# A change to a kernel

A Trainium2 kernel in raw Bass. Each change is traced through the code before it is run; then its result is given, and at the end why.

## The inputs

The reference program's inputs, by name, type and shape:

~~~text
x: float32 [2, 256, 512]
ctx_4096: float32 [2, 512, 512]
L0_attn_norm_w: float32 [512]
L0_attn_in_proj_w: float32 [18560, 512]
L0_attn_conv_w: float32 [10240, 4]
L0_attn_conv_b: float32 [10240]
L0_attn_dt_bias: float32 [128]
L0_attn_A_log: float32 [128]
L0_attn_Dp: float32 [128]
L0_attn_gnorm_w: float32 [8192]
L0_attn_out_proj_w: float32 [512, 8192]
L0_xattn_x1_scale: float32 [1]
L0_xattn_x1_zp: float32 [1]
L0_xattn_x2_scale: float32 [1]
L0_xattn_x2_zp: float32 [1]
L0_ffn_up: float32 [16, 32, 128]
L0_ffn_down: float32 [16, 128, 32]
L0_ffn_perm: int32 [512]
~~~

## The kernel

This version passes the check below. Parts that the changes do not touch are left out, as marked.

~~~python
from contextlib import ExitStack
import concourse.bass as bass
from concourse import mybir
F32 = mybir.dt.float32
F32R = mybir.dt.float32r
BF16 = mybir.dt.bfloat16
I32 = mybir.dt.int32
ALU = mybir.AluOpType
ACT = mybir.ActivationFunctionType
P = 128
BATCH, SEQ, D = 2, 256, 512
TOK = BATCH * SEQ
TT = TOK // P
DK = D // P
GROUPS, HEADS, HD = 8, 128, 64
GH = HEADS // GROUPS
INNER = HEADS * HD
GC = INNER // GROUPS
CT = GC // P
STEPS = GROUPS * CT
TAPS = 4
PAR = TAPS + 1
NIN = 2 + 2 * CT
NCONV = 2 + CT
LEAD = 1
LEAD_CONV = 2
EARLY = 6
EPS = 1e-5
W_RING, RAW_RING = 6, 6
WO_RING, RAWO_RING = 4, 2
E_RING = 4
MASKED = -1e30
CTX = 512
FH, FD, FM = 16, 32, 128
WARM = 16
WARM_A, WARM_B = 18, 20
MAGIC = 1.5 * 2.0 ** 23
B_STEP, C_STEP = 4, 6
FIRST_STEPS = 4
FIRST_LOADED, FIRST_CAST = 14, 13
def wait(eng, sem, value):
    if isinstance(value, int) and value <= 0:
        return
    eng.wait_ge(sem, value)
def is_first(n):
    return isinstance(n, int) and n == 0
def is_last(n):
    return isinstance(n, int) and n == GROUPS - 1
def extra_of(n, t):
    if is_last(n):
        return None
    return {B_STEP: ("B", t), C_STEP: ("C", t)}.get(t)
def before(n):
    return n - 1
def step_tiles(n, t):
    if t == CT:
        return [(n, ("g", CT - 1))]
    extra = extra_of(n, t)
    back = (0, ("C0", 0)) if is_first(n) and t == 0 else (n, ("g", t - 1)) if t else (n - 1, ("g", CT - 1))
    return [(n, ("h", t))] + ([(n, extra)] if extra else []) + [back]
def following(n, t):
    if is_last(n):
        return step_tiles(n, t + 1) if t < CT else []
    return step_tiles(n, t + 1) if t + 1 < CT else step_tiles(n + 1, 0)
def prepared_at(n, t):
    return following(n, t)[-1:] if is_first(n) and t == FIRST_STEPS else following(n, t)
def after_following(n, t):
    if is_last(n):
        return step_tiles(n, t + 2) if t + 2 <= CT else []
    return step_tiles(n, t + 2) if t + 2 < CT else step_tiles(n + 1, t + 2 - CT)
def body_tiles(n):
    return [tile for t in range(CT) for _, tile in step_tiles(n, t)] + ([("g", CT)] if is_last(n) else [])
def first_stream():
    return [("B0", 0)] + body_tiles(0)
def place(n, tile):
    if tile == ("g", CT - 1):
        return (n, NIN - 2) if is_last(n) else (n + 1, 1)
    return n, body_tiles(n).index(tile)
def ring_index(n, tile):
    return 0 if tile[0] == "B0" else LEAD + place(n, tile)[1]
def tile_index(n, tile):
    return 0 if tile[0] == "B0" else NIN * place(n, tile)[0] + ring_index(n, tile)
def conv_order(n, tile):
    if tile[0] == "B0":
        return 0
    order = [x for x in body_tiles(n) if x[0] != "g"].index(tile)
    return order + (1 if is_first(n) else LEAD_CONV)
def conv_index(n, tile):
    return NCONV * n + conv_order(n, tile)
def param_slot(tile):
    return {"B": 0, "C": 1, "B0": 0, "C0": 1}.get(tile[0], 2 + tile[1])
def lagged(n, t, lag):
    return (n, t - lag) if t >= lag else (n - 1, t - lag + CT)
def decoder_layer(nc, x, ctx_in, w_in, w_dt, w_out, conv_first, conv_par, norm_w, dt_bias, a_log, d_skip,
                  gnorm, quant, up, down, perm, perm_by_part, out):
    acs_dram = nc.dram_tensor("acs_rows", [HEADS, 3, BATCH, P], F32, kind="Internal").ap()
    with ExitStack() as ctx:
        def sb(name, shape, dt=F32):
            return ctx.enter_context(nc.sbuf_tensor(name, shape, dt))
        def psum(name, shape):
            return ctx.enter_context(nc.psum_tensor(name, shape, F32))
        def sem(name):
            return ctx.enter_context(nc.semaphore(name))
# ... lines 104 to 110 left out
        wo_hi = sb("wo_hi", [P, WO_RING, D], F32R)
        wo_lo = sb("wo_lo", [P, WO_RING, D], F32R)
        hid = sb("hid", [P, 4, TOK])
        gate = sb("gate", [P, 4, TOK])
        bc = sb("bc", [P, 2, TOK])
        th = sb("th", [P, 2, TOK])
        gth = sb("gth", [P, TOK])
        hdt = sb("hdt", [P, 2, TT, P])
        gm = sb("gm", [P, 3, BATCH, P])
        e = sb("e", [P, E_RING, 2, 3, BATCH, P])
        z = sb("z", [P, 2, TOK])
        z_hi = sb("z_hi", [P, 4, TOK], F32R)
        z_lo = sb("z_lo", [P, 4, TOK], F32R)
        sq = sb("sq", [P, TOK])
        sqsum = sb("sqsum", [P, TOK])
        ident_b = sb("ident_b", [P, P], BF16)
        ident = sb("ident", [P, P])
        ones = sb("ones", [P, 1])
        conv0 = sb("conv0", [P, 2 * PAR])
# ... lines 130 to 163 left out
        negrow = sb("negrow", [1, P])
        q2 = sb("q2", [P, BATCH * DK, D], BF16)
        ps_in = psum("ps_in", [P, 2, 512])
        ps_o = psum("ps_o", [P, TT, 512])
        ps_y = psum("ps_y", [P, 512])
        ps_t = psum("ps_t", [P, 512])
        s_x = [sem(f"x_loaded{t}") for t in range(TT)]
# ... lines 171 to 173 left out
        s_rawo = [sem(f"rawo_loaded{i}") for i in range(RAWO_RING)]
        s_rows = [sem(f"rows_loaded{i}") for i in range(E_RING)]
        s_ctx = [sem(f"context_loaded{i}") for i in range(2)]
        s_hi = sem("w_hi_done")
# ... lines 178 to 183 left out
        s_taps = sem("taps_done")
        s_cth = sem("conv_tanh_done")
        s_conv = sem("conv_done")
        s_gth = sem("gate_tanh_done")
        s_gate = sem("gate_done")
        s_t = sem("turn_ready")
        s_tf = sem("turn_free")
        s_sc = sem("scores_ready")
        s_gm = sem("scores_masked")
        s_msk = sem("rows_masked")
        s_exp = sem("exp_done")
        s_ma = sem("decay_diagonal_ready")
        s_mb = sem("decay_off_ready")
        s_y = sem("y_ready")
        s_z1 = sem("y_free")
        s_z = sem("z_done")
        s_zhi = sem("z_hi_done")
        s_zlo = sem("z_lo_done")
        s_sq = sem("square_done")
# ... lines 203 to 225 left out
        s_skip = sem("skip_spread")
        s_pa = sem("prologue_scalar")
        s_pp = sem("prologue_gpsimd")
        s_acs = sem("acs_stored")
        s_dtw = sem("dt_weights_split")
        s_perm = sem("perm_loaded")
        s_pk = sem("perm_kept")
        s_iota = sem("numbers_ready")
        s_qd = sem("quant_params")
        s_cs = sem("context_scaled")
        s_cc = sem("context_rounded")
        s_q2 = sem("context_quantised")
        s_ffw = sem("ffn_loaded")
        s_tp = sem("take_put_ready")
        s_uph = sem("up_hi_done")
        s_upl = sem("up_lo_done")
        s_cq = sem("q2_sums_ready")
        s_cr = sem("q2_sums_kept")
        s_ev = sem("variance_ready")
# ... lines 245 to 293 left out
        def out_bank(t):
            return ps_o[:, t, :]
        def feature_bank(k):
            return (ps_in[:, 0, :], ps_in[:, 1, :], ps_y[:, :], ps_t[:, :])[k]
        def up_banks(i):
            return ps_o[:, 2 * (i % 2):2 * (i % 2) + 2, :]
        def w_slot(n, tile):
            return ring_index(n, tile) % W_RING
        def raw_count(n, tile):
            if tile[0] == "B0":
                return 16
            return (NIN // RAW_RING * 16) * place(n, tile)[0] + 16 * (ring_index(n, tile) // RAW_RING + 1)
        def early(n, tile):
            return tile[0] == "B0" or (is_first(place(n, tile)[0]) and ring_index(n, tile) < EARLY)
        def in_bank(n, tile):
            i = ring_index(n, tile)
            if early(n, tile) and i >= 2:
                return ps_o[:, i - 2, :]
            return ps_in[:, i % 2, :]
        def conv_dst(tile):
            if tile[0] == "h":
                return hid[:, tile[1] % 4, :]
            return bc[:, {"B": 0, "C": 1}[tile[0][0]], :]
        def conv_par_of(tile):
            return (conv0, param_slot(tile) * PAR) if tile[0] in ("B0", "C0") else (curc, param_slot(tile) * PAR)
        block = ctx.enter_context(nc.Block())
        @block.sync
        def _(sp):
            def load_in(n, tile):
                j = tile_index(n, tile)
                wait(sp, s_lo, j - RAW_RING + 1)
                sp.dma_start(raw[:, w_slot(n, tile), :], w_in[bass.ds(j, 1), :, :].rearrange("a p c -> (a p) c"))\
                  .then_inc(s_raw[w_slot(n, tile)], 16)
# ... lines 327 to 331 left out
            loads = [(nw[:, :], norm_w), (hcol[:, 0:1], dt_bias), (hcol[:, 1:2], a_log), (conv0[:, :], conv_first),
                     (d2[:, :], d_skip), (gn_in[:, :], gnorm), (convp[:, :, :], conv_par),
                     (qs[:, :], quant.partition_broadcast(P))]
            for dst, src in loads:
                sp.dma_start(dst, src).then_inc(s_par, 16)
            def load_out(m, q):
                wait(sp, s_olo, CT * m + q - RAWO_RING + 1)
                sp.dma_start(rawo[:, q % RAWO_RING, :], w_out[bass.ds(CT * m + q, 1), :, :]
                             .rearrange("a p c -> (a p) c")).then_inc(s_rawo[q % RAWO_RING], 16)
            def load_rows(m, q):
                u = CT * m + q
                wait(sp, s_y, u - E_RING + 1)
                row = acs_dram[bass.ds(2 * u, 2), :, :, :].rearrange("h k b i -> (h k b i)")
                sp.dma_start(e[:, q % E_RING, :, :, :, :].rearrange("p h k b i -> p (h k b i)"),
                             row.partition_broadcast(P)).then_inc(s_rows[q % E_RING], 16)
            def load_context(c):
                wait(sp, s_q2, c - 1)
                sp.dma_start(craw[:, c % 2, :], ctx_in[c // DK, (c % DK) * P:(c % DK + 1) * P, :])\
                  .then_inc(s_ctx[c % 2], 16)
            def store_acs():
                sp.wait_ge(s_dtv, 3)
                for k in range(3):
                    sp.dma_start(acs_dram[:, k, :, :], acs.rearrange("p (b c i) -> p c b i", b=BATCH, c=2)
                                 [:, min(k, 1), :, :]).then_inc(s_acs, 16)
            def step(n, t):
                if t + 1 < CT:
                    load_rows(n, t + 1)
                if t + 1 == CT and not is_last(n):
                    load_rows(n + 1, 0)
                for tile in after_following(n, t):
                    load_in(*tile)
                load_out(*lagged(n, t, 1))
                if is_last(n):
                    load_context(t)
            def load_first(lo, hi):
                for tile in first_stream()[lo:hi]:
                    load_in(0, tile)
# ... lines 369 to 374 left out
            load_first(11, 12)
            sp.wait_ge(s_acs, 16 * 3)
            for q in range(3):
                load_rows(0, q)
# ... lines 379 to 401 left out
        def _(pool):
# ... lines 403 to 406 left out
            pool.wait_ge(s_pp, 3)
            pool.affine_select(out=ident[:, :], in_=ident[:, :], compare_op=ALU.not_equal, fill=1.0, base=0,
                               pattern=[[-1, P]], channel_multiplier=1).then_inc(s_pp, 1)
            pool.affine_select(out=sel[:, :], in_=sel[:, :], compare_op=ALU.is_ge, fill=0.0, base=0,
                               pattern=[[1, P]], channel_multiplier=-HD).then_inc(s_pp, 1)
            pool.wait_ge(s_pp, 5)
            pool.affine_select(out=sel[:, :], in_=sel[:, :], compare_op=ALU.is_ge, fill=0.0, base=HD - 1,
                               pattern=[[-1, P]], channel_multiplier=HD).then_inc(s_pp, 1)
            pool.iota(iota_row[:, :], [[1, D]], base=0, channel_multiplier=0,
                      allow_small_or_imprecise_dtypes=True).then_inc(s_iota, 1)
            pool.iota(dcol[:, :], [[P, DK]], base=0, channel_multiplier=1,
                      allow_small_or_imprecise_dtypes=True).then_inc(s_iota, 1)
            for k, two in enumerate((slice(0, 2), slice(2, 4))):
                pool.wait_ge(s_var, 2 * k + 2)
                pool.tensor_tensor(rstds[:, :, two], rstds[:, :, two], half[:, :, two], ALU.pow).then_inc(s_rst, 1)
            pool.wait_ge(s_pa, 2)
            pool.wait_ge(s_nt, TT)
            pool.tensor_tensor(wo_lo[:, dt_slot, :], wdt_raw, wo_hi[:, dt_slot, :].bitcast(F32),
                               ALU.subtract).then_inc(s_dtw, 1)
            def split(j, slot):
                pool.wait_ge(s_hi, j + 1)
                wait(pool, s_in, j - W_RING + 1)
                pool.tensor_tensor(w_lo[:, slot, :], raw[:, slot, :], w_hi[:, slot, :].bitcast(F32),
                                   ALU.subtract).then_inc(s_lo, 1)
            def split_in(n, tile):
                split(tile_index(n, tile), w_slot(n, tile))
            def split_out(m, q):
                u = CT * m + q
                pool.wait_ge(s_ohi, u + 1)
                wait(pool, s_ou, u - WO_RING + 1)
                pool.tensor_tensor(wo_lo[:, q % WO_RING, :], rawo[:, q % RAWO_RING, :],
                                   wo_hi[:, q % WO_RING, :].bitcast(F32), ALU.subtract).then_inc(s_olo, 1)
            def rows_arrived(m, q):
                pool.wait_ge(s_rows[q % E_RING], 16 * (CT // E_RING * m + q // E_RING + 1))
            def mask_rows(m, q):
                for k in (0, 2):
                    d = e[:, q % E_RING, :, k, :, :]
                    last = pool.affine_select(out=d, in_=d, compare_op=ALU.is_ge, fill=MASKED, base=0,
                                              pattern=[[0, 2], [0, BATCH], [1, P]], channel_multiplier=-1)
                last.then_inc(s_msk, 1)
            def decays_off(m, q):
                u = CT * m + q
                pool.wait_ge(s_exp, 2 * u + 1)
                if q == 0:
                    pool.wait_ge(s_gm, 2 * m + 2)
                o = e[:, q % E_RING, :, 1, :, :].rearrange("p h b i -> p h (b i)")
                pool.tensor_tensor(o, o, gm[:, 1, :, :].rearrange("p b i -> p (b i)").unsqueeze(1)
                                   .broadcast_to([P, 2, BATCH * P]), ALU.mult).then_inc(s_mb, 1)
            def add_square(m, q):
                pool.wait_ge(s_sq, CT * m + q + 1)
                if q > 1:
                    pool.wait_ge(s_sqs, (CT - 1) * m + q - 1)
                pool.tensor_tensor(sqsum[:, :], sqsum[:, :], sq[:, :], ALU.add).then_inc(s_sqs, 1)
            def group_rms(m):
                pool.wait_ge(s_ms, m + 1)
                pool.tensor_tensor(rgrp[:, :], ssum[:, :], half[:, 0, :], ALU.pow).then_inc(s_r, 1)
            def step(n, t):
                tiles = prepared_at(n, t)
                decays_off(*lagged(n, t, 2))
                if t == 3:
                    group_rms(n - 1)
                for tile in tiles[:-1]:
                    split_in(*tile)
                rows_arrived(n, t)
                split_in(*tiles[-1])
                m, q = lagged(n, t, 3)
                if q:
                    add_square(m, q)
                mask_rows(n, t)
                split_out(*lagged(n, t, 2))
            def split_first(lo, hi):
                for tile in first_stream()[lo:hi]:
                    split_in(0, tile)
            def mask_first(q):
                rows_arrived(0, q)
                mask_rows(0, q)
            split_first(0, 7)
            split_out(0, 0)
            split_first(7, 9)
            mask_first(0)
            mask_first(1)
            decays_off(0, 0)
            split_first(9, 10)
            decays_off(0, 1)
            mask_first(2)
            mask_first(3)
            split_first(10, 12)
            split_out(0, 1)
            split_first(12, FIRST_CAST)
            for t in range(FIRST_STEPS, CT):
                step(0, t)
            with pool.Fori(1, GROUPS - 1) as n:
                for t in range(CT):
                    step(n, t)
            for t in range(CT):
# ... lines 502 to 511 left out
            group_rms(last_m)
            for k, tiles in enumerate((slice(0, 2), slice(2, 4), slice(0, 2), slice(2, 4))):
                pool.wait_ge(s_ev, k + 1)
                pool.tensor_tensor(rstd[:, tiles], rstd[:, tiles], half[:, 0, tiles], ALU.pow).then_inc(s_ep, 1)
        @block.scalar
        def _(act):
            def cast(j, slot, loaded):
                act.wait_ge(s_raw[slot], loaded)
                wait(act, s_in, j - W_RING + 1)
                act.activation(w_hi[:, slot, :], raw[:, slot, :], ACT.Copy).then_inc(s_hi, 1)
            def cast_in(n, tile):
                cast(tile_index(n, tile), w_slot(n, tile), raw_count(n, tile))
            def cast_out(m, q):
                act.wait_ge(s_rawo[q % RAWO_RING], (CT // RAWO_RING * 16) * m + 16 * (q // RAWO_RING + 1))
                wait(act, s_ou, CT * m + q - WO_RING + 1)
                act.activation(wo_hi[:, q % WO_RING, :], rawo[:, q % RAWO_RING, :], ACT.Copy).then_inc(s_ohi, 1)
            def tap0(n, tile):
                act.wait_ge(s_in, tile_index(n, tile) + 1)
                if tile == ("h", 0):
                    act.wait_ge(s_curc, n + 1)
                if tile[0] == "h":
                    wait(act, s_z1, CT * n + tile[1] - 3)
                else:
                    act.wait_ge(s_sc, 2 * n + 2)
                at = param_slot(tile) * PAR
                act.activation(conv_dst(tile), in_bank(n, tile), ACT.Identity, scale=curc[:, at + 3:at + 4],
                               bias=curc[:, at + 4:at + 5]).then_inc(s_tap0, 1)
            def tanh_of(c, order, dst):
                act.wait_ge(s_taps, c + 1)
                wait(act, s_conv, c - 1)
                act.activation(th[:, order % 2, :], dst, ACT.Tanh, scale=0.5).then_inc(s_cth, 1)
            def conv_tanh(n, tile):
                tanh_of(conv_index(n, tile), conv_order(n, tile), conv_dst(tile))
            def tap0_first(tile):
                act.wait_ge(s_in, tile_index(0, tile) + 1)
                par, at = conv_par_of(tile)
                act.activation(conv_dst(tile), in_bank(0, tile), ACT.Identity, scale=par[:, at + 3:at + 4],
                               bias=par[:, at + 4:at + 5]).then_inc(s_tap0, 1)
            def gate_tanh(m, q):
                act.wait_ge(s_in, tile_index(m, ("g", q)) + 1)
                wait(act, s_gate, CT * m + q)
                act.activation(gth[:, :], in_bank(m, ("g", q)), ACT.Tanh, scale=0.5).then_inc(s_gth, 1)
            def exps(m, q):
                u = CT * m + q
                act.wait_ge(s_msk, u + 1)
                if q == 0:
                    act.wait_ge(s_curg, 2 * m + 2)
                for late in (0, 1):
                    for hh in range(2):
                        for b in range(BATCH):
                            h = 2 * q + hh
                            a = e[:, q % E_RING, hh, 2, b, :] if late else e[:, q % E_RING, hh, 0:2, b, :]
                            last = act.activation(a, a, ACT.Exp, bias=nag[:, 2 * b + late, h:h + 1])
                    last.then_inc(s_exp, 1)
            def z_high_and_square(m, q):
                u = CT * m + q
                act.wait_ge(s_z, u + 1)
                wait(act, s_ou, u - 3)
                act.activation(z_hi[:, q % 4, :], z[:, q % 2, :], ACT.Copy,
                               scale=curs[:, CT + q:CT + q + 1]).then_inc(s_zhi, 1)
                if q == 0:
                    wait(act, s_ss, m)
                else:
                    wait(act, s_sqs, (CT - 1) * m + q - 1)
                act.activation(sqsum[:, :] if q == 0 else sq[:, :], z[:, q % 2, :], ACT.Square).then_inc(s_sq, 1)
            def context_scale(c):
                act.wait_ge(s_ctx[c % 2], 16 * (c // 2 + 1))
                act.wait_ge(s_qd, 1)
                act.activation(craw[:, c % 2, :], craw[:, c % 2, :], ACT.Relu, scale=qd[:, 1:2], bias=qs[:, 3:4])\
                   .then_inc(s_cs, 1)
            def context_keep(c):
                act.wait_ge(s_cc, c + 1)
                act.activation(q2[:, c, :], craw[:, c % 2, :], ACT.Identity, bias=offset[:, :]).then_inc(s_q2, 1)
            def dt_exp():
                act.wait_ge(s_dtv, 1)
                act.activation(sp_e, sp_a, ACT.Exp, scale=-1.0).then_inc(s_dta, 1)
            def dt_log():
                act.wait_ge(s_dtv, 2)
                act.activation(sp_l, sp_w, ACT.Ln).then_inc(s_dta, 1)
            def dt_inverse():
                act.preload_act_table(ACT.Exp)
                act.wait_ge(s_dta, 2)
                act.activation(sp_r, sp_l, ACT.Exp, scale=-1.0).then_inc(s_dta, 1)
            def step(n, t):
                tiles = prepared_at(n, t)
                extra, earlier = extra_of(n, t), extra_of(n, t - 1)
                gate_tanh(*lagged(n, t, 2))
                for tile in tiles:
                    cast_in(*tile)
                if earlier:
                    conv_tanh(n, earlier)
                cast_out(*lagged(n, t, 2))
                if is_last(n) and t >= 2:
                    context_keep(t - 2)
                if is_last(n) and t >= 1:
                    context_scale(t - 1)
                tap0(n, ("h", t))
                exps(*lagged(n, t, 1))
                conv_tanh(n, ("h", t))
                if extra:
                    tap0(n, extra)
                z_high_and_square(*lagged(n, t, 2))
            def cast_first(lo, hi):
                for tile in first_stream()[lo:hi]:
                    cast_in(0, tile)
# ... lines 617 to 676 left out
            def norm_scale(t):
                act.wait_ge(s_aff, t // 2 + 1)
                act.activation(e1[:, t, :], res[:, t, :], ACT.Relu, scale=qa[:, t:t + 1],
                               bias=qb[:, t:t + 1]).then_inc(s_x1, 1)
# ... lines 681 to 703 left out
        def _(dve):
            chain = [0]
            def step_of(ins):
                chain[0] += 1
                ins.then_inc(s_v, 1)
                dve.wait_ge(s_v, chain[0])
# ... lines 710 to 712 left out
            for k, pair in enumerate(((0, 1), (2, 3))):
# ... lines 714 to 720 left out
                dve.wait_ge(s_v, 4 * k + 4)
                dve.tensor_scalar(rstds[:, 0, two], mv[:, two, 1], EPS, None, ALU.add).then_inc(s_var, 1)
                dve.wait_ge(s_var, 2 * k + 1)
                dve.scalar_tensor_tensor(rstds[:, 1, two], rstds[:, 0, two], EPS, mv[:, two, 1], ALU.mult, ALU.add)\
# ... lines 725 to 740 left out
            def start_residual(k):
                dve.tensor_scalar(res[:, k, :], res[:, k, :], resc[:, 0, k:k + 1], resc[:, 1, k:k + 1],
                                  ALU.mult, ALU.subtract).then_inc(s_res, 1)
            def dt_abs():
                dve.wait_ge(s_dt, 1)
                step_of(dve.tensor_scalar(sp_v, ps_y[:, :], hcol[:, 0:1], None, ALU.add))
                dve.scalar_tensor_tensor(sp_a, sp_v, -1.0, sp_v, ALU.mult, ALU.max).then_inc(s_dtv, 1)
            def dt_w():
                dve.wait_ge(s_dta, 1)
                dve.tensor_scalar(sp_w, sp_e, 1.0, None, ALU.add).then_inc(s_dtv, 1)
                dve.wait_ge(s_dtv, 2)
                step_of(dve.tensor_scalar(sp_a, sp_w, -1.0, None, ALU.add))
                step_of(dve.tensor_tensor(sp_c, sp_e, sp_a, ALU.subtract))
            def dt_sum():
                dve.wait_ge(s_dta, 3)
                step_of(dve.tensor_tensor(sp_c, sp_c, sp_r, ALU.mult))
                step_of(dve.tensor_tensor(sp_c, sp_c, sp_l, ALU.add))
                step_of(dve.scalar_tensor_tensor(dt_h, sp_v, 0.0, sp_c, ALU.max, ALU.add))
                step_of(dve.tensor_scalar(r1, dt_h, hcol[:, 2:3], -1.0, ALU.mult, ALU.mult))
            def dt_scan():
                for b in range(BATCH):
                    seq = slice(b * SEQ, (b + 1) * SEQ)
                    last = dve.tensor_tensor_scan(acs[:, seq], one_row[:, seq], r1[:, seq], 0.0, ALU.mult, ALU.add)
                last.then_inc(s_dtv, 1)
            def dt_keep():
                dve.wait_ge(s_dtt, 1)
                dve.tensor_scalar(naT[:, :, :], ps_t[:, :].rearrange("p (c h) -> p c h", c=TT), -1.0, None,
                                  ALU.mult).then_inc(s_dtT, 1)
                dve.wait_ge(s_dtt, 2)
                dve.tensor_scalar(dtT[:, :, :], ps_y[:, :].rearrange("p (c h) -> p c h", c=TT), 0.5, None,
                                  ALU.mult).then_inc(s_dtT, 1)
                dve.wait_ge(s_dtT, 2)
            def skip_params():
                dve.wait_ge(s_skip, 1)
                step_of(dve.tensor_scalar(skipgn[:, :, 0:CT], ps_t[:, 0:GROUPS * CT]
                                          .rearrange("p (g t) -> p g t", g=GROUPS), 0.5, None, ALU.mult))
# ... lines 777 to 792 left out
            def context_round(c):
                dve.wait_ge(s_cs, c + 1)
                dve.tensor_scalar(craw[:, c % 2, :], craw[:, c % 2, :], 255.0, MAGIC, ALU.min, ALU.add)\
                   .then_inc(s_cc, 1)
            def one_hot(k):
                if k == 0:
                    dve.wait_ge(s_iota, 2)
                    dve.wait_ge(s_pk, 2)
                    dve.wait_ge(s_in, LEAD + NIN * GROUPS - 1)
                dve.tensor_scalar(take[:, k, :], perm_row[:, :], dcol[:, k:k + 1], None, ALU.is_equal)\
                   .then_inc(s_tp, 1)
                dve.tensor_scalar(put[:, k, :], iota_row[:, :], perm_col[:, k:k + 1], None, ALU.is_equal)\
                   .then_inc(s_tp, 1)
            def taps_of(c, dst, bank, par, at):
                dve.wait_ge(s_tap0, c + 1)
                y = dst.rearrange("p (b s) -> p b s", b=BATCH)
                src = bank.rearrange("p (b s) -> p b s", b=BATCH)
                for a in range(1, TAPS):
                    last = dve.scalar_tensor_tensor(y[:, :, a:], src[:, :, 0:SEQ - a], par[:, at + 3 - a:at + 4 - a],
                                                    y[:, :, a:], ALU.mult, ALU.add)
                    if a < TAPS - 1:
                        last.then_inc(s_vt, 1)
                        dve.wait_ge(s_vt, (TAPS - 2) * c + a)
                last.then_inc(s_taps, 1)
            def silu_of(c, order, dst):
                dve.wait_ge(s_cth, c + 1)
                dve.scalar_tensor_tensor(dst, th[:, order % 2, :], 1.0, dst, ALU.add, ALU.mult).then_inc(s_conv, 1)
            def taps(n, tile):
                taps_of(conv_index(n, tile), conv_dst(tile), in_bank(n, tile), *conv_par_of(tile))
            def conv_silu(n, tile):
                silu_of(conv_index(n, tile), conv_order(n, tile), conv_dst(tile))
            def gated(m, q):
                dve.wait_ge(s_gth, CT * m + q + 1)
                dve.scalar_tensor_tensor(gate[:, q % 4, :], gth[:, :], 1.0, in_bank(m, ("g", q)), ALU.add, ALU.mult)\
                   .then_inc(s_gate, 1)
            def turned(m, q):
                u = CT * m + q
                dve.wait_ge(s_t, u + 1)
                wait(dve, s_y, u - 1)
                dve.tensor_tensor(
                    hdt[:, q % 2, :, :].rearrange("p c (h d) -> p c h d", h=2),
                    ps_t[:, :].rearrange("p (c h d) -> p c h d", c=TT, h=2),
                    dtg[:, :, 2 * q:2 * q + 2].unsqueeze(3).broadcast_to([P, TT, 2, HD]),
                    ALU.mult).then_inc(s_tf, 1)
            def masked_first_half(n):
                wait(dve, s_mb, CT * n)
                wait(dve, s_ma, CT * n)
                dve.wait_ge(s_sc, 2 * n + 1)
                src = ps_t[:, :].rearrange("p (b i) -> p b i", b=BATCH)
                dve.tensor_scalar(gm[:, 0:2, :, :].rearrange("p k b i -> p b k i"),
                                  src.rearrange("p b (k i) -> p b k i", k=2), 0.25, None, ALU.mult).then_inc(s_gm, 1)
            def masked_second_half(n):
                dve.wait_ge(s_sc, 2 * n + 2)
                dve.tensor_scalar(gm[:, 2, :, :].rearrange("p b i -> p (b i)"), ps_y[:, 0:BATCH * P], 0.25, None,
                                  ALU.mult).then_inc(s_gm, 1)
            def decays_diagonal(m, q):
                u = CT * m + q
                dve.wait_ge(s_exp, 2 * u + 2)
                if q == 0:
                    dve.wait_ge(s_gm, 2 * m + 2)
                a = e[:, q % E_RING, :, 0::2, :, :].rearrange("p h k b i -> p h k (b i)")
                g = gm[:, 0::2, :, :].rearrange("p k b i -> p k (b i)").unsqueeze(1)\
                    .broadcast_to([P, 2, 2, BATCH * P])
                dve.tensor_tensor(a, a, g, ALU.mult).then_inc(s_ma, 1)
            def conv_params(n):
                dve.wait_ge(s_tap0, LEAD_CONV + NCONV * n)
                dve.wait_ge(s_taps, LEAD_CONV + NCONV * n)
                dve.tensor_copy(curc[:, :], convp[:, bass.ds(n, 1), :].rearrange("p a c -> p (a c)"))\
                   .then_inc(s_curc, 1)
                dve.wait_ge(s_curc, n + 1)
            def group_params(n):
                wait(dve, s_exp, 2 * CT * n)
                wait(dve, s_tf, CT * n)
                dve.tensor_copy(dtg[:, :, :], dtT[:, :, bass.ds(n * GH, GH)]).then_inc(s_curg, 1)
                dve.tensor_copy(nag[:, :, :], naT[:, :, bass.ds(n * GH, GH)]).then_inc(s_curg, 1)
                dve.wait_ge(s_curg, 2 * n + 2)
            def ssd_params(m):
                wait(dve, s_zhi, CT * m)
                wait(dve, s_zlo, CT * m)
                dve.tensor_copy(curs[:, :], skipgn[:, bass.ds(m, 1), :].rearrange("p a c -> p (a c)"))\
                   .then_inc(s_curs, 1)
                dve.wait_ge(s_curs, m + 1)
            def skip_and_gate(m, q):
                u = CT * m + q
                dve.wait_ge(s_y, u + 1)
                wait(dve, s_sq, u - 1)
                dve.scalar_tensor_tensor(z[:, q % 2, :], hid[:, q % 4, :], curs[:, q:q + 1], ps_y[:, :],
                                         ALU.mult, ALU.add).then_inc(s_z1, 1)
                dve.wait_ge(s_z1, u + 1)
                dve.tensor_tensor(z[:, q % 2, :], z[:, q % 2, :], gate[:, q % 4, :], ALU.mult).then_inc(s_z, 1)
            def z_low(m, q):
                u = CT * m + q
                dve.wait_ge(s_zhi, u + 1)
                wait(dve, s_ou, u - 3)
                dve.scalar_tensor_tensor(z_lo[:, q % 4, :], z[:, q % 2, :], curs[:, CT + q:CT + q + 1],
                                         z_hi[:, q % 4, :].bitcast(F32), ALU.mult, ALU.subtract).then_inc(s_zlo, 1)
            def mean_square(m):
                dve.wait_ge(s_ss, m + 1)
                dve.tensor_scalar(ssum[:, :], ps_t[:, 0:TT], 1.0 / (4 * GC), EPS, ALU.mult, ALU.add)\
                   .then_inc(s_ms, 1)
            def add_output(t):
                dve.scalar_tensor_tensor(res[:, t, :], out_bank(t), rgrp[:, t:t + 1], res[:, t, :],
                                         ALU.mult, ALU.add).then_inc(s_of, 1)
            def step(n, t):
                extra, earlier = extra_of(n, t), extra_of(n, t - 1)
                if t == 0:
                    conv_params(n)
                decays_diagonal(*lagged(n, t, 2))
                gated(*lagged(n, t, 2))
                if t == 2:
                    ssd_params(n)
                if t == 1:
                    group_params(n)
                if earlier:
                    conv_silu(n, earlier)
                if t == 3:
                    dve.wait_ge(s_r, n)
                    dve.wait_ge(s_ou, CT * n)
                    for k in range(TT):
                        add_output(k)
                turned(*lagged(n, t, 1))
                taps(n, ("h", t))
                if is_first(n):
                    start_residual(t - FIRST_STEPS)
                skip_and_gate(*lagged(n, t, 2))
                if extra:
                    taps(n, extra)
                conv_silu(n, ("h", t))
                z_low(*lagged(n, t, 2))
                if t == 1:
                    masked_first_half(n)
                    masked_second_half(n)
                if t == 2:
                    mean_square(n - 1)
                if is_last(n) and t >= 1:
                    context_round(t - 1)
# ... lines 929 to 984 left out
            mean_square(last_m)
            def variance(tiles):
                dve.wait_ge(s_v, chain[0])
                for t in tiles:
                    dve.bn_aggr(mv[:, t, :], stats[:, t, :]).then_inc(s_v, 1)
                chain[0] += 2
                dve.wait_ge(s_v, chain[0])
                two = slice(tiles[0], tiles[0] + 2)
                dve.tensor_scalar(rstd[:, two], mv[:, two, 1], EPS, None, ALU.add).then_inc(s_ev, 1)
            def statistics(t):
                dve.bn_stats(stats[:, t, :], res[:, t, :]).then_inc(s_v, 1)
                chain[0] += 1
            def quant_scales(tiles):
                two = slice(tiles[0], tiles[0] + 2)
                step_of(dve.tensor_scalar(qa[:, two], rstd[:, two], qd[:, 0:1], None, ALU.mult))
                step_of(dve.tensor_tensor(qb[:, two], mv[:, two, 0], qa[:, two], ALU.mult))
                dve.tensor_scalar(qb[:, two], qb[:, two], -1.0, qs[:, 1:2], ALU.mult, ALU.add).then_inc(s_aff, 1)
            def round_norm(t):
                dve.wait_ge(s_x1, t + 1)
                step_of(dve.tensor_scalar(e1[:, t, :], e1[:, t, :], 255.0, MAGIC, ALU.min, ALU.add))
                dve.tensor_scalar(q1[:, t, :], e1[:, t, :], -(MAGIC + 128.0), None, ALU.add).then_inc(s_q1, 1)
            def normalise(t):
                dve.wait_ge(s_ep, 3 + t // 2)
                dve.tensor_scalar(e1[:, t, :], res[:, t, :], mv[:, t, 0:1], rstd[:, t:t + 1],
                                  ALU.subtract, ALU.mult).then_inc(s_f, 1)
# ... lines 1010 to 1030 left out
            def add_product(t):
                dve.wait_ge(s_pr, t + 1)
                step_of(dve.scalar_tensor_tensor(res[:, t, :], out_bank(t), qd[:, 4:5], res[:, t, :],
                                                 ALU.mult, ALU.add))
                statistics(t)
# ... lines 1036 to 1056 left out
            for k in range(DK):
                dve.wait_ge(s_dn, k + 1)
                src = feature_bank(k)
                step_of(dve.tensor_copy(f_hi[:, k, :], src))
                dve.tensor_tensor(f_lo[:, k, :], src, f_hi[:, k, :].bitcast(F32), ALU.subtract).then_inc(s_dlo, 1)
            for t in range(TT):
                dve.wait_ge(s_fin, t + 1)
# ... lines 1064 to 1066 left out
        def _(pe):
            def split3(dst, lhs, rhs, first, last):
                (lh, ll), (rh, rl) = lhs, rhs
                pe.matmul(dst, lh, rh, start=first, stop=False)
                pe.matmul(dst, lh, rl, start=False, stop=False)
                return pe.matmul(dst, ll, rh, start=False, stop=last)
# ... lines 1073 to 1090 left out
            def project_tile(j, slot, bank):
                pe.wait_ge(s_lo, j + 1)
                for k in range(DK):
                    cols = slice(k * P, (k + 1) * P)
                    last = split3(bank, (w_hi[:, slot, cols], w_lo[:, slot, cols]), (h_hi[:, k, :], h_lo[:, k, :]),
                                  k == 0, k == DK - 1)
                last.then_inc(s_in, 1)
# ... lines 1098 to 1113 left out
            def project(n, tile):
                bank_taken_from(n, tile)
                project_tile(tile_index(n, tile), w_slot(n, tile), in_bank(n, tile))
            def dt_turn():
                pe.wait_ge(s_dtv, 3)
                pe.wait_ge(s_v, 2 * TT + 8)
                for part, bank in ((acs, ps_t), (dt_h, ps_y)):
                    for t in range(TT):
                        last = pe.transpose(bank[:, t * P:(t + 1) * P], part[:, t * P:(t + 1) * P], ident[:, :])
                    last.then_inc(s_dtt, 1)
            def turn(m, q):
                u = CT * m + q
                pe.wait_ge(s_conv, conv_index(m, ("h", q)) + 1)
                wait(pe, s_tf, u)
                if q == 1 or q == 0 and is_first(m):
                    pe.wait_ge(s_gm, 2 * m + 1)
                if q == 2:
                    wait(pe, s_ms, m)
                for c in range(TT):
                    last = pe.transpose(ps_t[:, c * P:(c + 1) * P], hid[:, q % 4, c * P:(c + 1) * P], ident[:, :])
                last.then_inc(s_t, 1)
            def scores(n):
                pe.wait_ge(s_conv, LEAD_CONV + NCONV * n + (1 if is_first(n) else 0))
                if is_first(n):
                    pe.wait_ge(s_dtT, 2)
                else:
                    pe.wait_ge(s_tf, CT * n + 1)
                for b in range(BATCH):
                    at = b * SEQ
                    last = pe.matmul(ps_t[:, at:at + SEQ], bc[:, 0, at:at + P], bc[:, 1, at:at + SEQ],
                                     start=True, stop=True)
                last.then_inc(s_sc, 1)
                wait(pe, s_z1, CT * n)
                for b in range(BATCH):
                    at = b * SEQ + P
                    last = pe.matmul(ps_y[:, b * P:(b + 1) * P], bc[:, 0, at:at + P], bc[:, 1, at:at + P],
                                     start=True, stop=True)
                last.then_inc(s_sc, 1)
            def outputs(m, q):
                u = CT * m + q
                pe.wait_ge(s_tf, u + 1)
                pe.wait_ge(s_ma, u + 1)
                pe.wait_ge(s_mb, u + 1)
                wait(pe, s_z1, u)
                if q == 0:
                    pe.wait_ge(s_gm, 2 * m + 2)
                for b in range(BATCH):
                    at = b * SEQ
                    for half_seq in range(2):
                        for hh in range(2):
                            rows_ = slice(HD * hh, HD * (hh + 1))
                            w = hdt[:, q % 2, 2 * b + half_seq, HD * hh:HD * (hh + 1)]
                            if half_seq == 0:
                                last = pe.matmul(ps_y[rows_, at:at + SEQ], w, e[:, q % E_RING, hh, 0:2, b, :],
                                                 start=True, stop=False, skip_group_check=True)
                            else:
                                last = pe.matmul(ps_y[rows_, at + P:at + SEQ], w, e[:, q % E_RING, hh, 2, b, :],
                                                 start=False, stop=True, skip_group_check=True)
                last.then_inc(s_y, 1)
            def token_sums(m):
                pe.wait_ge(s_tf, CT * (m + 1) + 2)
                pe.wait_ge(s_sqs, (CT - 1) * (m + 1))
                for t in range(TT):
                    last = pe.matmul(ps_t[:, t:t + 1], sqsum[:, t * P:(t + 1) * P], ones[:, :],
                                     start=True, stop=True)
                last.then_inc(s_ss, 1)
            def last_token_sums():
                pe.wait_ge(s_tf, STEPS)
                pe.wait_ge(s_sqs, (CT - 1) * GROUPS - 1)
                pe.wait_ge(s_sq, STEPS)
                for t in range(TT):
                    for part in (sqsum, sq):
                        last = pe.matmul(ps_t[:, t:t + 1], part[:, t * P:(t + 1) * P], ones[:, :],
                                         start=(part is sqsum), stop=(part is sq))
                last.then_inc(s_ss, 1)
# ... lines 1189 to 1204 left out
            def step(n, t):
                tiles = step_tiles(n, t)
                project(*tiles[0])
                turn(*lagged(n, t, 1))
                outputs(*lagged(n, t, 2))
                for tile in tiles[1:]:
                    project(*tile)
                if t == 1:
                    scores(n)
                if t == 2:
                    token_sums(n - 1)
                out_tile(*lagged(n, t, 3))
            def project_first(lo, hi):
                for tile in first_stream()[lo:hi]:
                    project(0, tile)
# ... lines 1220 to 1247 left out
            def keep_busy(bank, count):
                for _ in range(count):
                    pe.matmul(bank, ones_b[:, :], q2[:, 0, :], start=True, stop=True, skip_group_check=True)
            pe.wait_ge(s_q2, BATCH * DK)
            pe.wait_ge(s_taps, LEAD_CONV + NCONV * GROUPS - 2)
            pe.wait_ge(s_gate, STEPS)
# ... lines 1254 to 1306 left out
            def up_pair(i):
                k, heads = i // 2, (2 * (i % 2), 2 * (i % 2) + 1)
                pe.wait_ge(s_plo, k + 1)
                wait(pe, s_gl, i - 1)
                for w, p in ((up_hi, p_hi), (up_hi, p_lo), (up_lo, p_hi)):
                    for j in heads:
                        r = slice(FD * j, FD * (j + 1))
                        last = pe.matmul(ps_o[:, j, :], w[r, k, :], p[r, k, :], start=(w is up_hi and p is p_hi),
                                         stop=(w is up_lo), skip_group_check=True)
                last.then_inc(s_up, 1)
            def down_product(k):
                pe.wait_ge(s_gl, 2 * k + 2)
                for h in range(4 * k, 4 * k + 4):
                    last = pe.matmul(feature_bank(k)[FD * (h % 4):FD * (h % 4) + FD, :], down_sb[:, h, :],
                                     gel[h // 2][:, h % 2, :], start=True, stop=True, skip_group_check=True)
                last.then_inc(s_dn, 1)
            def put_back(k, t):
                pe.wait_ge(s_dlo, k + 1)
                for part in (f_hi, f_lo):
                    last = pe.matmul(out_bank(t), part[:, k, t * P:(t + 1) * P], put[:, k, :],
                                     start=(k == 0 and part is f_hi), stop=(k == DK - 1 and part is f_lo),
                                     skip_group_check=True)
                if k == DK - 1:
                    last.then_inc(s_fin, 1)
# ... lines 1331 to 1341 left out
_INS = ["x", "ctx", "w_in", "w_dt", "w_out", "conv_first", "conv_par", "norm_w", "dt_bias", "a_log", "d_skip",
        "gnorm", "quant", "up", "down", "perm", "perm_by_part"]
def lay_out(np, i):
    w = np.asarray(i["L0_attn_in_proj_w"])
    bcn = GROUPS * P
    def tiles(rows):
        r = rows.reshape(-1, P, DK, P)
        return r.transpose(0, 3, 2, 1)
# ... lines 1350 to 1386 left out
def kernel(**inputs):
# ... lines 1388 to 1393 left out
    for name in _INS:
        a = np.ascontiguousarray(laid[name])
        arrays[f"in_{name}"] = a
        args.append(nc.dram_tensor(f"in_{name}", a.shape, mybir.dt.from_np(a.dtype), kind="ExternalInput").ap())
    args.append(nc.dram_tensor("out_x", (TOK, D), F32, kind="ExternalOutput").ap())
# ... lines 1399 to 1402 left out
~~~

## The check

Each version is built for the chip and then run in the instruction-level simulator with its race detector on. The run must end, and the outputs must be finite and agree with the reference within bounds. A version can fail by a data race, a semaphore race, a deadlock, NaN or inf, wrong values, a read of memory that it has not written, or a refusal by the build. The simulator fills memory that was never written with NaN and refuses most reads of bytes that still belong to an earlier tile.

## Change 1, to the kernel above

~~~diff
--- before.py
+++ after.py
@@ -352,7 +352,7 @@
                 sp.wait_ge(s_dtv, 3)
                 for k in range(3):
                     sp.dma_start(acs_dram[:, k, :, :], acs.rearrange("p (b c i) -> p c b i", b=BATCH, c=2)
-                                 [:, min(k, 1), :, :]).then_inc(s_acs, 16)
+                                 [:, 1 - k % 2, :, :]).then_inc(s_acs, 16)
             def step(n, t):
                 if t + 1 < CT:
                     load_rows(n, t + 1)
@@ -439,18 +439,16 @@
             def rows_arrived(m, q):
                 pool.wait_ge(s_rows[q % E_RING], 16 * (CT // E_RING * m + q // E_RING + 1))
             def mask_rows(m, q):
-                for k in (0, 2):
-                    d = e[:, q % E_RING, :, k, :, :]
-                    last = pool.affine_select(out=d, in_=d, compare_op=ALU.is_ge, fill=MASKED, base=0,
-                                              pattern=[[0, 2], [0, BATCH], [1, P]], channel_multiplier=-1)
-                last.then_inc(s_msk, 1)
+                d = e[:, q % E_RING, :, 0:2, :, :].rearrange("p h k b i -> p h (k b) i")
+                pool.affine_select(out=d, in_=d, compare_op=ALU.is_ge, fill=MASKED, base=0,
+                                   pattern=[[0, 2], [0, 2 * BATCH], [1, P]], channel_multiplier=-1).then_inc(s_msk, 1)
             def decays_off(m, q):
                 u = CT * m + q
                 pool.wait_ge(s_exp, 2 * u + 1)
                 if q == 0:
                     pool.wait_ge(s_gm, 2 * m + 2)
-                o = e[:, q % E_RING, :, 1, :, :].rearrange("p h b i -> p h (b i)")
-                pool.tensor_tensor(o, o, gm[:, 1, :, :].rearrange("p b i -> p (b i)").unsqueeze(1)
+                o = e[:, q % E_RING, :, 2, :, :].rearrange("p h b i -> p h (b i)")
+                pool.tensor_tensor(o, o, gm[:, 2, :, :].rearrange("p b i -> p (b i)").unsqueeze(1)
                                    .broadcast_to([P, 2, BATCH * P]), ALU.mult).then_inc(s_mb, 1)
             def add_square(m, q):
                 pool.wait_ge(s_sq, CT * m + q + 1)
@@ -560,7 +558,7 @@
                     for hh in range(2):
                         for b in range(BATCH):
                             h = 2 * q + hh
-                            a = e[:, q % E_RING, hh, 2, b, :] if late else e[:, q % E_RING, hh, 0:2, b, :]
+                            a = e[:, q % E_RING, hh, 0, b, :] if late else e[:, q % E_RING, hh, 1:3, b, :]
                             last = act.activation(a, a, ACT.Exp, bias=nag[:, 2 * b + late, h:h + 1])
                     last.then_inc(s_exp, 1)
             def z_high_and_square(m, q):
@@ -839,20 +837,20 @@
                 wait(dve, s_ma, CT * n)
                 dve.wait_ge(s_sc, 2 * n + 1)
                 src = ps_t[:, :].rearrange("p (b i) -> p b i", b=BATCH)
-                dve.tensor_scalar(gm[:, 0:2, :, :].rearrange("p k b i -> p b k i"),
+                dve.tensor_scalar(gm[:, 1:3, :, :].rearrange("p k b i -> p b k i"),
                                   src.rearrange("p b (k i) -> p b k i", k=2), 0.25, None, ALU.mult).then_inc(s_gm, 1)
             def masked_second_half(n):
                 dve.wait_ge(s_sc, 2 * n + 2)
-                dve.tensor_scalar(gm[:, 2, :, :].rearrange("p b i -> p (b i)"), ps_y[:, 0:BATCH * P], 0.25, None,
+                dve.tensor_scalar(gm[:, 0, :, :].rearrange("p b i -> p (b i)"), ps_y[:, 0:BATCH * P], 0.25, None,
                                   ALU.mult).then_inc(s_gm, 1)
             def decays_diagonal(m, q):
                 u = CT * m + q
                 dve.wait_ge(s_exp, 2 * u + 2)
                 if q == 0:
                     dve.wait_ge(s_gm, 2 * m + 2)
-                a = e[:, q % E_RING, :, 0::2, :, :].rearrange("p h k b i -> p h k (b i)")
-                g = gm[:, 0::2, :, :].rearrange("p k b i -> p k (b i)").unsqueeze(1)\
-                    .broadcast_to([P, 2, 2, BATCH * P])
+                a = e[:, q % E_RING, :, 0:2, :, :].rearrange("p h k b i -> p h (k b i)")
+                g = gm[:, 0:2, :, :].rearrange("p k b i -> p (k b i)").unsqueeze(1)\
+                    .broadcast_to([P, 2, 2 * BATCH * P])
                 dve.tensor_tensor(a, a, g, ALU.mult).then_inc(s_ma, 1)
             def conv_params(n):
                 dve.wait_ge(s_tap0, LEAD_CONV + NCONV * n)
@@ -1164,10 +1162,10 @@
                             rows_ = slice(HD * hh, HD * (hh + 1))
                             w = hdt[:, q % 2, 2 * b + half_seq, HD * hh:HD * (hh + 1)]
                             if half_seq == 0:
-                                last = pe.matmul(ps_y[rows_, at:at + SEQ], w, e[:, q % E_RING, hh, 0:2, b, :],
+                                last = pe.matmul(ps_y[rows_, at:at + SEQ], w, e[:, q % E_RING, hh, 1:3, b, :],
                                                  start=True, stop=False, skip_group_check=True)
                             else:
-                                last = pe.matmul(ps_y[rows_, at + P:at + SEQ], w, e[:, q % E_RING, hh, 2, b, :],
+                                last = pe.matmul(ps_y[rows_, at + P:at + SEQ], w, e[:, q % E_RING, hh, 0, b, :],
                                                  start=False, stop=True, skip_group_check=True)
                 last.then_inc(s_y, 1)
             def token_sums(m):
~~~

### Trace

1. Hunks in order.
 - `store_acs`: the half index for `acs_dram[:, k]` goes from `min(k, 1)` to `1 - k % 2`.
 - `mask_rows`: two selects on planes 0 and 2 become one on planes 0 and 1 of `e`, still one increment of `s_msk`.
 - `decays_off`: plane 1 becomes plane 2, in `e` and `gm`.
 - `exps`: the early operand goes from `0:2` to `1:3`, the late one from plane 2 to plane 0.
 - `masked_first_half`: writes `gm[:, 1:3]` instead of `0:2`. `masked_second_half`: writes `gm[:, 0]` instead of `gm[:, 2]`.
 - `decays_diagonal`: `0::2` becomes `0:2` in `e` and `gm`, with k, b, i merged.
 - `outputs`: the moving operand is `1:3` for `half_seq == 0` and plane 0 otherwise.

2. `store_acs`. The view `"p (b c i) -> p c b i"` has c = 0 for the first 128 tokens and c = 1 for the second.
 - Old: k = 0, 1, 2 gave c = 0, 1, 1.
 - New: 1 - 0 = 1, 1 - 1 = 0, 1 - 0 = 1, so k = 0, 1, 2 gives c = 1, 0, 1.
 - The slice stays [128, 2, 128] against `acs_dram[:, k, :, :]` of the same shape. Three stores of 16 still make the `sp.wait_ge(s_acs, 16 * 3)` total.
 - Roles needed are one first-half diagonal, one second-half diagonal and one off-diagonal plane of second-half rows. There is one c = 0 plane and two c = 1 planes, so plane 1 must be first-half diagonal, and 0 and 2 split the other two roles. Each consumer below is tested against that.

3. `load_rows` copies the whole `"h k b i -> (h k b i)"` run of two heads into one ring slot, and `e` has the same h, k, b, i order. Plane k of DRAM therefore lands in plane k of `e`; the change needs no edit here. Slots: u = 0 in slot 0, u = 5 in slot 1, u = 63 in slot 3. Reuse waits on `s_y`, counted per unit by `outputs`, and that count is unchanged.

4. `mask_rows` shape. Strides in `e`: h 768, k 256, b 128, i 1 elements. Can k and b merge? The k stride 256 equals 2 × 128, so `(k b)` is 4 at stride 128. The operand is [128, 2, 4, 128], three free dims as before. The pattern `[[0, 2], [0, 2 * BATCH], [1, P]]` is 2, 4, 128, which matches. Input and output are the same SBUF range, within GpSimd's reach.
 - The predicate is i - p >= 0 over each 128 run, the same for every merged index.
 - Planes 0 and 1 are masked, that is, second-half c = 1 and first-half c = 0. Plane 2 stays unmasked, so it must be the off-diagonal one.

5. `s_msk` counts. Previously only the second select incremented; now the sole one does. One per unit, so `act.wait_ge(s_msk, u + 1)` still meets its unit: value 1 at u = 0, 64 at u = 63. Does the unmasked plane 2 have an arrival order before ACT reads it? `rows_arrived` on Pool precedes `mask_rows` in `mask_first` and in `step`, and the select cannot increment before that wait. The full slot's DMA reached 16, so plane 2 is ordered transitively. The direct `exps` wait on `s_msk` closes it.

6. `exps`. With late = 0 the operand is `e[..., hh, 1:3, b, :]`, [128, 2, 128], bias column `2 * b` (first-half sources). Planes 1 and 2 are first-half rows and second-half rows against first-half sources: first-half diagonal and off-diagonal. With late = 1 it is plane 0, bias `2 * b + 1`, second-half rows against second-half sources, which is masked. Roles agree with steps 2 and 4.
 - Could an unmasked exponent overflow? That would arise if a diagonal plane were left unmasked. Planes 0 and 1 are the diagonal ones and both are filled with `MASKED`; plane 2 pairs later rows with earlier sources, as plane 1 did before.
 - Increments: early finishes at 2u + 1, late at 2u + 2, from the last activation of each, and ScalarE's queue is strict FIFO.

7. `decays_off` waits `s_exp >= 2u + 1`, then multiplies plane 2 by `gm[:, 2]`. Plane 2 is written in the early set, so 2u + 1 is the right count; at u = 0 this is 1, at u = 12 it is 25. Meanwhile ACT may write plane 0 in its late pass and DVE may multiply planes 0 and 1: element ranges per h are 0–255, 256–511 and 512–767, all disjoint. `o` is [128, 2, 256], and the broadcast `gm` plane is 256 wide with 2 heads.

8. `decays_diagonal` waits `2 * u + 2`, covering planes 1 (early) and 0 (late). `"p h k b i -> p h (k b i)"` over `0:2`: 256 = 2 × 128, so it merges to 512 contiguous, [128, 2, 512]. `gm[:, 0:2]` as `p (k b i)` is 512, and the broadcast target `[P, 2, 2 * BATCH * P]` is [128, 2, 512]. Element order is k, b, i on both sides. Both inputs start at partition 0, so the quadrant rule that the Trainium skill states for two SBUF inputs is met.

9. `gm` contents. `src` splits each batch's 256 columns of `ps_t` into k = 0 (first-half) and k = 1 (second-half) against first-half sources from `bc[:, 0, at:at + P]`. The destination `gm[:, 1:3]`, permuted to b k i, puts the first into plane 1 and the second into plane 2: first diagonal and off-diagonal. `gm[:, 0]` takes `ps_y`, whose scores use `at = b * SEQ + P` on both sides: second diagonal. All three match steps 7 and 8. Index 1:3 lies inside the 3 planes.

10. Is overwriting `gm` at a new group still ordered? `masked_first_half(n)` waits `s_mb` and `s_ma` at CT × n.
 - n = 1: 8 off products and 8 diagonal products are done, so no reader of planes 0, 1 or 2 from group 0 remains. The write of plane 0 follows on the same engine after both waits.
 - n = 7: 56 of each.
 - Readers of the new group wait `s_gm >= 2m + 2` at q = 0 on both Pool and DVE, after both writes; for later q the queue order after that wait serves. `turn` waits `s_gm >= 2m + 1` for the read of `ps_t`, and that read is still the first increment.

11. `outputs`. `half_seq == 0`: weights `2 * b`, moving `1:3` of batch b, [128, 2, 128] = 256 columns into `at:at + SEQ`. Plane 1 comes first, giving the first-half outputs; plane 2 next, giving second-half outputs from first-half sources. `half_seq == 1`: plane 0, 128 columns into `at + P:at + SEQ` from weights `2 * b + 1`. Correct placement. PSUM flags and bank order are untouched. Data arrival: `s_ma >= u + 1` covers planes 0 and 1, `s_mb >= u + 1` covers plane 2, so the early matmul reading both is ordered after both engines.

12. Other uses of `e`, `gm` or `acs_dram`, or buffers overlapping them, could sit in omitted declarations and prologue or tail lines; those are left out, and so are the prologue and tail calls on some engines. No printed line names an old plane number elsewhere: the remaining `e[` use, in `load_rows`, takes whole slots.

13. Weighing. The plane permutation old 0, 1, 2 to new 1, 2, 0 is applied in storing, masking, exponentials, scores, products and matmuls, with unchanged semaphore counts and legal shapes. The riskiest access is Pool's read of plane 2 after only `2u + 1`; it is closed by `e[:, q % E_RING, hh, 1:3, b, :]` being the early operand. No fault is found, so the version is forecast to pass.

Verdict before the run: it passes the check (chance of passing: 95 in 100).

### Result

The version passed the check. It also gave the right result on a Trainium2 chip.

## Why change 1 passed

A near version produced NaN or inf:

~~~text
NonfiniteError: dt.float32@e_set+256:[[6144, 128], [256, 2], [1, 128]]_acted has 4255 nonfinite elements, 12.9852294921875%
~~~

From that version to this one (the hunks that bear on the fault; 3 others are left out):

~~~diff
--- before.py
+++ after.py
@@ -30,4 +30,5 @@
 WO_RING, RAWO_RING = 4, 2
 E_RING = 4
+MASKED = -1e30
 CTX = 512
 FH, FD, FM = 16, 32, 128
@@ -417,8 +417,4 @@
             pool.iota(dcol[:, :], [[P, DK]], base=0, channel_multiplier=1,
                       allow_small_or_imprecise_dtypes=True).then_inc(s_iota, 1)
-            pool.memset(causal[:, :, :], 0.25).then_inc(s_causal, 1)
-            pool.wait_ge(s_causal, 1)
-            pool.affine_select(out=causal[:, 0, :], in_=causal[:, 0, :], compare_op=ALU.is_ge, fill=0.0, base=0,
-                               pattern=[[1, P]], channel_multiplier=-1).then_inc(s_causal, 1)
             for k, two in enumerate((slice(0, 2), slice(2, 4))):
                 pool.wait_ge(s_var, 2 * k + 2)
@@ -441,4 +437,10 @@
                 pool.tensor_tensor(wo_lo[:, q % WO_RING, :], rawo[:, q % RAWO_RING, :],
                                    wo_hi[:, q % WO_RING, :].bitcast(F32), ALU.subtract).then_inc(s_olo, 1)
+            def rows_arrived(m, q):
+                pool.wait_ge(s_rows[q % E_RING], 16 * (CT // E_RING * m + q // E_RING + 1))
+            def mask_rows(m, q):
+                d = e[:, q % E_RING, :, 0:2, :, :].rearrange("p h k b i -> p h (k b) i")
+                pool.affine_select(out=d, in_=d, compare_op=ALU.is_ge, fill=MASKED, base=0,
+                                   pattern=[[0, 2], [0, 2 * BATCH], [1, P]], channel_multiplier=-1).then_inc(s_msk, 1)
             def decays_off(m, q):
                 u = CT * m + q
@@ -462,19 +464,29 @@
                 if t == 3:
                     group_rms(n - 1)
-                for tile in tiles:
+                for tile in tiles[:-1]:
                     split_in(*tile)
+                rows_arrived(n, t)
+                split_in(*tiles[-1])
                 m, q = lagged(n, t, 3)
                 if q:
                     add_square(m, q)
+                mask_rows(n, t)
                 split_out(*lagged(n, t, 2))
             def split_first(lo, hi):
                 for tile in first_stream()[lo:hi]:
                     split_in(0, tile)
+            def mask_first(q):
+                rows_arrived(0, q)
+                mask_rows(0, q)
             split_first(0, 7)
             split_out(0, 0)
             split_first(7, 9)
+            mask_first(0)
+            mask_first(1)
             decays_off(0, 0)
             split_first(9, 10)
             decays_off(0, 1)
+            mask_first(2)
+            mask_first(3)
             split_first(10, 12)
             split_out(0, 1)
@@ -540,5 +552,5 @@
             def exps(m, q):
                 u = CT * m + q
-                act.wait_ge(s_rows[q % E_RING], 16 * (CT // E_RING * m + q // E_RING + 1))
+                act.wait_ge(s_msk, u + 1)
                 if q == 0:
                     act.wait_ge(s_curg, 2 * m + 2)
@@ -826,13 +838,10 @@
                 dve.wait_ge(s_sc, 2 * n + 1)
                 src = ps_t[:, :].rearrange("p (b i) -> p b i", b=BATCH)
-                dve.wait_ge(s_causal, 2)
-                dve.tensor_tensor(gm[:, 1:3, :, :].rearrange("p k b i -> p b k i"),
-                                  src.rearrange("p b (k i) -> p b k i", k=2),
-                                  causal[:, :, :].unsqueeze(1).broadcast_to([P, BATCH, 2, P]),
-                                  ALU.mult).then_inc(s_gm, 1)
+                dve.tensor_scalar(gm[:, 1:3, :, :].rearrange("p k b i -> p b k i"),
+                                  src.rearrange("p b (k i) -> p b k i", k=2), 0.25, None, ALU.mult).then_inc(s_gm, 1)
             def masked_second_half(n):
                 dve.wait_ge(s_sc, 2 * n + 2)
-                dve.tensor_tensor(gm[:, 0, :, :], ps_y[:, 0:BATCH * P].rearrange("p (b i) -> p b i", b=BATCH),
-                                  causal[:, 0:1, :].broadcast_to([P, BATCH, P]), ALU.mult).then_inc(s_gm, 1)
+                dve.tensor_scalar(gm[:, 0, :, :].rearrange("p b i -> p (b i)"), ps_y[:, 0:BATCH * P], 0.25, None,
+                                  ALU.mult).then_inc(s_gm, 1)
             def decays_diagonal(m, q):
                 u = CT * m + q
@@ -843,5 +852,5 @@
                 g = gm[:, 0:2, :, :].rearrange("p k b i -> p (k b i)").unsqueeze(1)\
                     .broadcast_to([P, 2, 2 * BATCH * P])
-                dve.scalar_tensor_tensor(a, a, 1.0, g, ALU.min, ALU.mult).then_inc(s_ma, 1)
+                dve.tensor_tensor(a, a, g, ALU.mult).then_inc(s_ma, 1)
             def conv_params(n):
                 dve.wait_ge(s_tap0, LEAD_CONV + NCONV * n)
~~~

The version holds because old planes 0, 1, 2 become 1, 2, 0 in every producer and consumer. The easiest break was the mask: a diagonal plane reaching `ACT.Exp` unmasked. The stores put first-half rows in plane 1 and second-half rows in planes 0 and 2, and the biases in `exps` make planes 1 and 0 the first-half and second-half diagonals. `d = e[:, q % E_RING, :, 0:2, :, :]` fills the entries of both with column i below partition p with `MASKED` before `act.wait_ge(s_msk, u + 1)` opens, and the exponential of -1e30 is zero. Plane 2, off-diagonal, needs no mask.

The near version had no `mask_rows`: its `exps` waited on `s_rows` where this one waits on `s_msk`, and the triangle was removed afterwards by `causal`. The message names offset 256 with pattern [256, 2], [1, 128]. With a row of 6144 elements that is slot 0, hh 0, planes 1 and 2, batch 0, exactly the early operand `1:3`. The 4255 nonfinite results are 12.985 percent of 32768, and fit within the 8128 excluded entries of the plane 1 triangle. That they lie in plane 1 is likely; the message gives no positions.

The near version's `ALU.min` with 1.0 came after the activation. It would clamp an inf on a chip (not run), but the checker stops at the activation's output. The rule comes from the message: nonfinite values in an activation's output fail.

The trace in hindsight. Step 6 decided it, with steps 2 and 4: it asked whether an unmasked exponent could overflow and closed that with the two masked diagonal planes. The near run's message shows that this was the real danger. Recounted and correct: 256 = 2 × 128 for the merge, `s_exp` 25 at u = 12, `s_msk` 64 at u = 63, 8 and 56 products before `gm` is overwritten. Step 12 left open the omitted declarations and the prologue and tail calls; the pass and the correct chip result settle that doubt for this version.

To carry over. When planes of a shared buffer are renumbered around an exponential, trace each plane from its store through the mask to the activation, and check that every plane whose excluded entries could overflow is filled before the exponential reads it, since a clamp or zero mask after it comes too late for the nonfinite check.
